# A change to a kernel

A Trainium2 kernel in raw Bass. Each change is traced through the code before it is run; then its result is given, and at the end why.

## The inputs

From the reference program:

~~~python
kernel_name = 'mk_conv_seq_d1_conv_nchw256_70c581'
~~~

The reference program's inputs, by name, type and shape:

~~~text
x: float32 [8, 256, 160, 160]
L0_conv_fusion_w: float32 [256, 1024]
L0_conv_fusion_b: float32 [256]
L0_conv_bn1_g: float32 [256]
L0_conv_bn1_b: float32 [256]
L0_conv_bn1_m: float32 [256]
L0_conv_bn1_v: float32 [256]
L0_conv_sa_w: float32 [1, 2, 7, 7]
L0_conv_ca_w1: float32 [16, 256]
L0_conv_ca_w2: float32 [256, 16]
L0_conv_proj_w: float32 [1024, 256]
L0_conv_proj_b: float32 [1024]
L0_conv_bn2_g: float32 [1024]
L0_conv_bn2_b: float32 [1024]
L0_conv_bn2_m: float32 [1024]
L0_conv_bn2_v: float32 [1024]
~~~

## The kernel

This version passes the check below.

~~~python
from contextlib import ExitStack
import concourse.bass as bass
from concourse import mybir
F32 = mybir.dt.float32
F32R = mybir.dt.float32r
BF16 = mybir.dt.bfloat16
ALU = mybir.AluOpType
ACT = mybir.ActivationFunctionType
AX = mybir.AxisListType
P = 128
EPS = 1e-5
ROWS = [5] * 16
EXTRA = 6
THIRD = 40
CPX = 800
class Slot:
    def __init__(self, k, tiles, lag, nt):
        self.k = k
        self.a = k < nt
        self.turn = 1 <= k <= nt
        self.c = lag <= k < nt + lag
        self.c_next = lag <= k + 1 < nt + lag
        self.load_next = k + 1 < nt
        self.load_second = k + 2 < nt
        self.b, self.t = divmod(k, tiles)
        self.u = k % 2
        self.kc = k - lag
        self.pc = self.kc % 2
        self.kn = self.kc + 1
        self.pn = self.kn % 2
        self.c_is_first = k == lag
        self.first_of_image = self.c and self.kc % tiles == 0
        self.next_is_first = self.c_next and self.kn % tiles == 0
        self.nb = self.b - 1
        self.phase = self.t if self.b >= 1 and self.t <= lag - tiles and self.nb < nt // tiles else None
def haar_block(nc, x, fusion_w, fusion_b, bn1_g, bn1_b, bn1_m, bn1_v, sa_w, ca_w1, ca_w2,
               proj_w, proj_b, bn2_g, bn2_b, bn2_m, bn2_v, out):
    B, C, H, W = x.shape
    H2, W2 = H // 2, W // 2
    CT = C // P
    TILES = len(ROWS)
    LAG = TILES + EXTRA
    NT = B * TILES
    RMAX = max(ROWS)
    PXM = RMAX * W2
    XPM = 4 * PXM
    NPX = H2 * W2
    RINGPX = 3 * THIRD * W2
    NCH = NPX // CPX
    HID = ca_w1.shape[0]
    OC = proj_w.shape[0]
    NB = OC // P
    KS = sa_w.shape[2]
    PAD = KS // 2
    HP = H2 + 2 * PAD
    NK = 2 * KS
    FIRST = [sum(ROWS[:t]) for t in range(TILES)]
    assert C == 2 * P and W2 == H2 <= P and sum(ROWS) == H2 == 2 * THIRD and PXM <= 512
    assert THIRD in FIRST and TILES % 2 == 0 and NPX % CPX == 0 and THIRD * W2 % CPX == 0 and NCH == 8
    x_v = x.rearrange("b (i p) h w -> b i p (h w)", p=P)
    out_v = out.rearrange("b (i p) h w -> b i p (h w)", p=P)
    sig_dram = nc.dram_tensor("sig_scratch", [1, NPX], F32, kind="Internal").ap()
    def px_of(k):
        return ROWS[k % TILES] * W2
    def ring_px(b, px, n):
        half, rest = divmod(px, THIRD * W2)
        at = (2 * b + half) % 3 * THIRD * W2 + rest
        return slice(at, at + n)
    def ring(k):
        b, t = divmod(k, TILES)
        return ring_px(b, FIRST[t] * W2, px_of(k))
    def dram(v, k, i):
        b, t = divmod(k, TILES)
        return v[b, i, :, 4 * FIRST[t] * W2:4 * (FIRST[t] + ROWS[t]) * W2]
    with ExitStack() as ctx:
        def sb(name, shape, dt=F32):
            return ctx.enter_context(nc.sbuf_tensor(name, shape, dt))
        def sem(name):
            return ctx.enter_context(nc.semaphore(name))
        fused = sb("fused", [P, CT, RINGPX])
        xin = sb("xin", [P, CT, XPM])
        x_hi = sb("x_hi", [P, CT, XPM], F32R)
        x_lo = sb("x_lo", [P, CT, XPM], F32R)
        xre = sb("xre", [P, 2, CT, XPM])
        wf_hi = sb("wf_hi", [P, CT, 4, C], F32R)
        wf_lo = sb("wf_lo", [P, CT, 4, C], F32R)
        wp_hi = sb("wp_hi", [P, CT, OC], F32R)
        wp_lo = sb("wp_lo", [P, CT, OC], F32R)
        y_hi = sb("y_hi", [P, 2, CT, PXM], F32R)
        y_lo = sb("y_lo", [P, 2, CT, PXM], F32R)
        relu = sb("relu", [P, 2, PXM])
        sd = sb("sd", [P, 2, 2 * PXM])
        cell = sb("cell", [P, XPM])
        mx = sb("mx", [P, 2, PXM])
        sm = sb("sm", [P, 2, PXM])
        sigb = sb("sigb", [P, 2, CPX])
        junk = sb("junk", [P, CPX], BF16)
        maps = sb("maps", [W2, 2, HP])
        band = sb("band", [W2, NK, W2])
        sig = sb("sig", [H2, W2])
        ident = sb("ident", [P, P])
        ones = sb("ones", [P, 2])
        eye_pad = sb("eye_pad", [W2, W2 + 2 * PAD])
        taps = sb("taps", [W2, NK * KS])
        mlp_w = sb("mlp_w", [P, 4, P])
        v1 = sb("v1", [P, 5, CT])
        v2 = sb("v2", [P, 5, NB])
        t1 = sb("t1", [P, 4, CT + NB])
        bias1 = t1[:, 3, 0:CT]
        bias2 = t1[:, 3, CT:CT + NB]
        nbias2 = sb("nbias2", [P, NB])
        both = sb("both", [P, 2, CT])
        part = sb("part", [P, 2, CT, NCH])
        pool = sb("pool", [P, CT, 2])
        hid = sb("hid", [P, 2])
        logit = sb("logit", [P, CT])
        ch = sb("ch", [P, CT])
        stage = xre[:, :, :, :].rearrange("p a b c -> p (a b c)")
        fw = stage[:, 0:CT * 4 * C].rearrange("p (t q c) -> p t q c", t=CT, q=4)
        fh = stage[:, 8 * C:8 * C + CT * 4 * C].rearrange("p (t q c) -> p t q c", t=CT, q=4)
        pw = stage[:, 16 * C:16 * C + NB * C].rearrange("p (t c) -> p t c", t=NB)
        tmp = cell[:, 0:4 * C].rearrange("p (q c) -> p q c", q=4)
        tmp2 = sigb[:, :, :].rearrange("p a b -> p (a b)")[:, 0:4 * C].rearrange("p (q c) -> p q c", q=4)
        m1 = mx[:, 0, 0:C]
        m2 = mx[:, 1, 0:CT * P].rearrange("p (t h) -> p t h", t=CT)
        pp = [ctx.enter_context(nc.psum_tensor(f"pp{j}", [P, 512], F32)) for j in range(4)]
        pf = [ctx.enter_context(nc.psum_tensor(f"pf{j}", [P, 512], F32)) for j in range(2)]
        pm = ctx.enter_context(nc.psum_tensor("pm", [P, 1024], F32))
        MEANS = 896
        w_landed = sem("w_landed")
        v_landed = sem("v_landed")
        mlp_landed = sem("mlp_landed")
        taps_landed = sem("taps_landed")
        m_zero = sem("m_zero")
        ident_ready = sem("ident_ready")
        pool_mem = sem("pool_mem")
        ones_ready = sem("ones_ready")
        var_ready = sem("var_ready")
        root_ready = sem("root_ready")
        dve_step = sem("dve_step")
        fh_ready = sem("fh_ready")
        pw_ready = sem("pw_ready")
        wf_psum = sem("wf_psum")
        wfhi_ready = sem("wfhi_ready")
        wflo_ready = sem("wflo_ready")
        wp_psum = sem("wp_psum")
        wphi_ready = sem("wphi_ready")
        wplo_ready = sem("wplo_ready")
        mlp_psum = sem("mlp_psum")
        mlp_ready = sem("mlp_ready")
        bias_ready = sem("bias_ready")
        band_pass = sem("band_pass")
        x_landed = [sem(f"x_landed{i}") for i in range(CT)]
        xhi_ready = [sem(f"xhi_ready{i}") for i in range(CT)]
        xlo_ready = [sem(f"xlo_ready{i}") for i in range(CT)]
        x_used0 = sem("x_used0")
        f_psum = sem("f_psum")
        f_ready = sem("f_ready")
        mx_ready = sem("mx_ready")
        sm_ready = sem("sm_ready")
        t_psum = sem("t_psum")
        map_ready = sem("map_ready")
        conv_psum = sem("conv_psum")
        sig_ready = sem("sig_ready")
        sig_stored = sem("sig_stored")
        sigb_landed = [sem(f"sigb_landed{p}") for p in range(2)]
        mult_done = sem("mult_done")
        csum_done = sem("csum_done")
        pool_ready = sem("pool_ready")
        hid_psum = sem("hid_psum")
        hid_ready = sem("hid_ready")
        logit_psum = sem("logit_psum")
        logit_ready = sem("logit_ready")
        ch_ready = sem("ch_ready")
        hi_ready = sem("hi_ready")
        lo_ready = sem("lo_ready")
        p_psum = sem("p_psum")
        r_ready = sem("r_ready")
        sd_ready = sem("sd_ready")
        cell_ready = sem("cell_ready")
        added_v = sem("added_v")
        added_p = sem("added_p")
        xre_landed = [[sem(f"xre_landed{p}{i}") for i in range(CT)] for p in range(2)]
        stored = [[sem(f"stored{p}{i}") for i in range(CT)] for p in range(2)]
        LL, LH, HL, HH = range(4)
        GATED = {1: (0, 1), 2: (2, 3), 3: (4, 5), 4: (6, 7)}
        LAST = LAG - TILES
        def need(eng, s, value):
            if value > 0:
                eng.wait_ge(s, value)
        slots = [Slot(k, TILES, LAG, NT) for k in range(NT + LAG)]
        def pairs(i, k):
            return xin[:, i, 0:4 * px_of(k)].rearrange("p (z w s) -> p s z w", w=W2, s=2)
        def halves(v, i, k):
            return v[:, i, 0:4 * px_of(k)].rearrange("p (s z w) -> p s z w", s=2, w=W2)
        def residual(eng, ops, kc, i, hand, added):
            g = 2 * kc + i
            n = 2 * px_of(kc)
            part_of = slice(hand * n, (hand + 1) * n)
            eng.wait_ge(xre_landed[kc % 2][i], 16 * (kc // 2 + 1))
            eng.wait_ge(cell_ready, 2 * (g + 1))
            x_part = xre[:, kc % 2, i, part_of]
            ops.tensor_tensor(x_part, x_part, cell[:, part_of], ALU.add).then_inc(added, 1)
        block = ctx.enter_context(nc.Block())
        @block.sync
        def _(sp):
            sp.dma_start(fw, fusion_w.rearrange("(t p) (q c) -> p t q c", p=P, q=4)).then_inc(w_landed, 16)
            with nc.allow_non_contiguous_dma(reason="per-channel vectors"):
                for i, v in enumerate((fusion_b, bn1_g, bn1_b, bn1_m, bn1_v)):
                    sp.dma_start(v1[:, i, :], v.rearrange("(t p) -> p t", p=P)).then_inc(v_landed, 16)
            for i in range(CT):
                sp.dma_start(xin[:, i, 0:4 * px_of(0)], dram(x_v, 0, i)).then_inc(x_landed[i], 16)
            with nc.allow_non_contiguous_dma(reason="per-channel vectors"):
                for i, v in enumerate((proj_b, bn2_g, bn2_b, bn2_m, bn2_v)):
                    sp.dma_start(v2[:, i, :], v.rearrange("(t p) -> p t", p=P)).then_inc(v_landed, 16)
            sp.dma_start(pw, proj_w.rearrange("(t p) c -> p t c", p=P)).then_inc(w_landed, 16)
            sp.wait_ge(m_zero, 2)
            sp.dma_start(m1[0:HID, :], ca_w1).then_inc(mlp_landed, 16)
            with nc.allow_non_contiguous_dma(reason="short rows"):
                sp.dma_start(m2[:, :, 0:HID], ca_w2.rearrange("(t p) h -> p t h", p=P)).then_inc(mlp_landed, 16)
            sp.dma_start(taps[:, :], sa_w.rearrange("o m y x -> o (m y x)").to_broadcast([W2, NK * KS])
                         ).then_inc(taps_landed, 16)
            def load_x(k, i):
                sp.wait_ge(xlo_ready[i], k)
                sp.dma_start(xin[:, i, 0:4 * px_of(k)], dram(x_v, k, i)).then_inc(x_landed[i], 16)
            def load_residual(kc, i):
                need(sp, stored[kc % 2][i], 16 * (kc // 2))
                sp.dma_start(xre[:, kc % 2, i, 0:4 * px_of(kc)], dram(x_v, kc, i)
                             ).then_inc(xre_landed[kc % 2][i], 16)
            def store(kc, i):
                sp.wait_ge(added_v, 2 * kc + i + 1)
                sp.wait_ge(added_p, 2 * kc + i + 1)
                sp.dma_start(dram(out_v, kc, i), xre[:, kc % 2, i, 0:4 * px_of(kc)]
                             ).then_inc(stored[kc % 2][i], 16)
            def load_sig(c):
                sp.dma_start(sigb[:, c % 2, :], sig_dram[:, c * CPX:(c + 1) * CPX].to_broadcast([P, CPX])
                             ).then_inc(sigb_landed[c % 2], 16)
            def reload(s, c):
                sp.wait_ge(mult_done, CT * (NCH * s.nb + c - 1))
                load_sig(c)
            def body(s):
                if s.phase == 1:
                    need(sp, mult_done, CT * NCH * s.nb)
                    sp.wait_ge(sig_ready, s.nb + 1)
                    sp.dma_start(sig_dram.rearrange("o (h w) -> (o h) w", w=W2), sig[:, :]
                                 ).then_inc(sig_stored, 16)
                    sp.wait_ge(sig_stored, 16 * (s.nb + 1))
                    load_sig(0)
                    load_sig(1)
                if s.load_second:
                    load_x(s.k + 2, 0)
                if s.c_next:
                    if s.kn == 0:
                        sp.wait_ge(wplo_ready, 4)
                        sp.wait_ge(wp_psum, 4)
                    load_residual(s.kn, 0)
                if s.phase in (2, 3, 4):
                    for c in GATED[s.phase]:
                        reload(s, c)
                if s.c and not s.c_is_first:
                    store(s.kc - 1, 1)
                if s.load_second:
                    load_x(s.k + 2, 1)
                if s.c_next:
                    load_residual(s.kn, 1)
                if s.c:
                    store(s.kc, 0)
            for i in range(CT):
                load_x(1, i)
            for s in slots:
                body(s)
            store(NT - 1, 1)
            for p in range(2):
                for i in range(CT):
                    sp.wait_ge(stored[p][i], 16 * (NT // 2))
        @block.gpsimd
        def _(gp):
            nc.gpsimd.memset(m1, 0.0).then_inc(m_zero, 1)
            nc.gpsimd.memset(mx[:, 1, 0:CT * P], 0.0).then_inc(m_zero, 1)
            nc.gpsimd.memset(ident[:, :], 0.0).then_inc(pool_mem, 1)
            nc.gpsimd.memset(eye_pad[:, :], 0.0).then_inc(pool_mem, 1)
            nc.gpsimd.memset(maps[:, :, :], 0.0).then_inc(ones_ready, 1)
            nc.gpsimd.memset(ones[:, :], 1.0).then_inc(ones_ready, 1)
            gp.wait_ge(pool_mem, 2)
            nc.gpsimd.affine_select(out=ident[:, :], in_=ident[:, :], compare_op=ALU.not_equal, fill=1.0,
                                    base=0, pattern=[[-1, P]], channel_multiplier=1).then_inc(ident_ready, 1)
            nc.gpsimd.affine_select(out=eye_pad[:, :], in_=eye_pad[:, :], compare_op=ALU.not_equal, fill=1.0,
                                    base=PAD, pattern=[[-1, W2 + 2 * PAD]], channel_multiplier=1
                                    ).then_inc(ident_ready, 1)
            def channel_sum(s):
                n = px_of(s.k)
                gp.wait_ge(f_ready, CT * (s.k + 1))
                gp.wait_ge(mx_ready, s.k + 1)
                need(gp, t_psum, s.k - 1)
                nc.gpsimd.tensor_tensor(sm[:, s.u, 0:n], fused[:, 0, ring(s.k)], fused[:, 1, ring(s.k)],
                                        ALU.add).then_inc(sm_ready, 1)
            def body(s):
                if s.c and not s.c_is_first:
                    if s.load_next:
                        gp.wait_ge(xlo_ready[0], s.k + 2)
                    residual(gp, nc.gpsimd, s.kc - 1, 1, 1, added_p)
                if s.a:
                    channel_sum(s)
                if s.c:
                    if s.load_next:
                        gp.wait_ge(xlo_ready[1], s.k + 2)
                    residual(gp, nc.gpsimd, s.kc, 0, 1, added_p)
            for s in slots:
                body(s)
            residual(gp, nc.gpsimd, NT - 1, 1, 1, added_p)
        @block.tensor
        def _(pe):
            pe.wait_ge(ident_ready, 1)
            pe.wait_ge(fh_ready, 8)
            for q in range(4):
                for i in range(CT):
                    for o in range(CT):
                        mm = pe.transpose(pp[q][:, (i * CT + o) * P:(i * CT + o + 1) * P],
                                          fh[:, o, q, i * P:(i + 1) * P], ident[:, :])
                mm.then_inc(wf_psum, 1)
            pe.wait_ge(pw_ready, 1)
            for q in range(4):
                bank = pf[q] if q < 2 else pm[:, (q - 2) * 512:(q - 1) * 512]
                for o in range(4):
                    mm = pe.transpose(bank[:, o * P:(o + 1) * P],
                                      pw[:, (q % 2) * 4 + o, (q // 2) * P:(q // 2 + 1) * P], ident[:, :])
                mm.then_inc(wp_psum, 1)
            pe.wait_ge(mlp_landed, 32)
            pe.wait_ge(wflo_ready, 1)
            for i in range(CT):
                pe.transpose(pp[0][:, i * P:(i + 1) * P], m1[:, i * P:(i + 1) * P], ident[:, :])
            for i in range(CT):
                mm = pe.transpose(pp[0][:, (CT + i) * P:(CT + i + 1) * P], m2[:, i, :], ident[:, :])
            mm.then_inc(mlp_psum, 1)
            pe.wait_ge(wflo_ready, 4)
            pe.wait_ge(wplo_ready, 4)
            pe.wait_ge(mlp_ready, 1)
            pe.wait_ge(ones_ready, 2)
            def project(s, i):
                g = 2 * s.kc + i
                n_px = px_of(s.kc)
                for n, j in enumerate((LH, LL, HH, HL)):
                    if j in (LH, HH):
                        need(pe, r_ready, 2 * g - 1 + n // 2)
                    else:
                        need(pe, sd_ready, 4 * g - 2 + n - 1)
                    cols = slice(j * C + i * P, j * C + (i + 1) * P)
                    for kt in range(CT):
                        for m, (w, y) in enumerate(((wp_hi, y_hi), (wp_lo, y_hi), (wp_hi, y_lo))):
                            mm = pe.matmul(pp[j][:, 0:n_px], w[:, kt, cols], y[:, s.pc, kt, 0:n_px],
                                           start=(kt == 0 and m == 0), stop=(kt == CT - 1 and m == 2))
                    mm.then_inc(p_psum, 1)
            def fusion(s, i):
                n_px = px_of(s.k)
                pe.wait_ge(xlo_ready[i], s.k + 1)
                xh, xl = (v[:, i, 0:4 * n_px].rearrange("p (s y e w) -> p s y e w", s=2, e=2, w=W2)
                          for v in (x_hi, x_lo))
                for q in range(4):
                    for o in range(CT):
                        if i == 0 and q == 0:
                            need(pe, f_ready, CT * (s.k - 1) + o + 1)
                        for m, (w, v) in enumerate(((wf_hi, xh), (wf_lo, xh), (wf_hi, xl))):
                            mm = pe.matmul(pf[o][:, 0:n_px].rearrange("p (y w) -> p y w", w=W2),
                                           w[:, i, q, o * P:(o + 1) * P], v[:, q % 2, :, q // 2, :],
                                           start=(i == 0 and q == 0 and m == 0),
                                           stop=(i == CT - 1 and q == 3 and m == 2))
                        if i == 0 and q == 3 and o == CT - 1:
                            mm.then_inc(x_used0, 1)
                        if i == CT - 1 and q == 3:
                            mm.then_inc(f_psum, 1)
            def turn(s):
                k = s.k - 1
                rows = ROWS[k % TILES]
                pe.wait_ge(mx_ready, k + 1)
                pe.wait_ge(sm_ready, k + 1)
                need(pe, map_ready, 2 * k)
                if s.phase == 1:
                    pe.wait_ge(sig_ready, s.nb + 1)
                if s.phase == LAST:
                    pe.wait_ge(logit_ready, s.nb + 1)
                for r in range(rows):
                    pe.transpose(pm[0:W2, r * P:(r + 1) * P], mx[:, k % 2, r * W2:(r + 1) * W2], ident[:, :])
                for r in range(rows):
                    mm = pe.matmul(pm[0:W2, MEANS + r:MEANS + r + 1], sm[:, k % 2, r * W2:(r + 1) * W2],
                                   ones[:, 0:1], start=True, stop=True)
                mm.then_inc(t_psum, 1)
            def body(s):
                if s.a:
                    fusion(s, 0)
                if s.phase == LAST:
                    pe.wait_ge(hid_ready, s.nb + 1)
                    for i in range(CT):
                        mm = pe.matmul(pm[:, 512 + 2 * i:514 + 2 * i], mlp_w[:, CT + i, :], hid[:, :],
                                       start=True, stop=True)
                    mm.then_inc(logit_psum, 1)
                    if s.a:
                        fusion(s, 1)
                    if s.turn:
                        turn(s)
                if s.c:
                    pe.wait_ge(lo_ready, CT * (s.kc + 1))
                    project(s, 0)
                if s.phase != LAST:
                    if s.turn:
                        turn(s)
                    if s.a:
                        fusion(s, 1)
                if s.c:
                    project(s, 1)
                if s.phase == 0:
                    pe.wait_ge(map_ready, 2 * s.k)
                    pe.wait_ge(band_pass, KS * NK)
                    for j in range(NK):
                        mm = pe.matmul(pm[0:H2, 0:W2], maps[:, j // KS, j % KS:j % KS + H2], band[:, j, :],
                                       start=(j == 0), stop=(j == NK - 1))
                    mm.then_inc(conv_psum, 1)
                if s.phase == LAST - 1:
                    pe.wait_ge(pool_ready, 2 * (s.nb + 1))
                    if s.turn:
                        pe.wait_ge(map_ready, 2 * s.k)
                    for i in range(CT):
                        mm = pe.matmul(pm[:, 0:2], mlp_w[:, i, :], pool[:, i, :],
                                       start=(i == 0), stop=(i == CT - 1))
                    mm.then_inc(hid_psum, 1)
            for s in slots:
                body(s)
        @block.scalar
        def _(act):
            def x_upper(k, i):
                act.wait_ge(x_landed[i], 16 * (k + 1))
                need(act, *((x_used0, k) if i == 0 else (f_psum, CT * k)))
                nc.scalar.activation(halves(x_hi, i, k), pairs(i, k), ACT.Copy).then_inc(xhi_ready[i], 1)
            act.wait_ge(var_ready, 2)
            nc.scalar.activation(t1[:, 1, :], t1[:, 0, :], ACT.Sqrt).then_inc(root_ready, 1)
            for q in range(4):
                act.wait_ge(wf_psum, q + 1)
                nc.scalar.activation(wf_hi[:, :, q, :], pp[q][:, :].rearrange("p (i o) -> p i o", i=CT),
                                     ACT.Copy).then_inc(wfhi_ready, 1)
            for i in range(CT):
                x_upper(0, i)
            for q in range(4):
                act.wait_ge(wp_psum, q + 1)
                bank = pf[q][:, :] if q < 2 else pm[:, (q - 2) * 512:(q - 1) * 512]
                nc.scalar.activation(wp_hi[:, q // 2, (q % 2) * 512:(q % 2 + 1) * 512], bank,
                                     ACT.Copy).then_inc(wphi_ready, 1)
            act.wait_ge(mlp_psum, 1)
            nc.scalar.activation(mlp_w[:, :, :].rearrange("p a b -> p (a b)"), pp[0][:, :],
                                 ACT.Copy).then_inc(mlp_ready, 1)
            act.wait_ge(bias_ready, 3)
            def relus(s, i):
                g = 2 * s.kc + i
                n_px = px_of(s.kc)
                for n, j in enumerate((LH, HH)):
                    act.wait_ge(p_psum, 4 * g + 1 + 2 * n)
                    need(act, sd_ready, 4 * g - 2 + 2 * n)
                    nc.scalar.activation(relu[:, n, 0:n_px], pp[j][:, 0:n_px], ACT.Relu,
                                         bias=bias2[:, j * CT + i:j * CT + i + 1]).then_inc(r_ready, 1)
            def chunk_means(s, c):
                act.wait_ge(mult_done, CT * (NCH * s.nb + c + 1))
                need(act, pool_ready, 2 * s.nb)
                for i in range(CT):
                    need(act, csum_done, CT * (NCH * s.nb + c) + i)
                    nc.scalar.activation(junk[:, :], fused[:, i, ring_px(s.nb, c * CPX, CPX)],
                                         ACT.Copy, scale=1.0 / NPX,
                                         accum_out=part[:, 0, i, c:c + 1]).then_inc(csum_done, 1)
            def upper(kc):
                n_px = px_of(kc)
                need(act, p_psum, 8 * (kc - 1))
                for i in range(CT):
                    nc.scalar.activation(y_hi[:, kc % 2, i, 0:n_px], fused[:, i, ring(kc)], ACT.Copy,
                                         scale=ch[:, i:i + 1]).then_inc(hi_ready, 1)
            def body(s):
                if s.phase == 1:
                    act.wait_ge(conv_psum, s.nb + 1)
                    need(act, sig_stored, 16 * s.nb)
                    nc.scalar.activation(sig[:, :], pm[0:H2, 0:W2], ACT.Sigmoid).then_inc(sig_ready, 1)
                if s.phase == LAST:
                    act.wait_ge(hid_psum, s.nb + 1)
                    nc.scalar.activation(hid[:, :], pm[:, 0:2], ACT.Relu).then_inc(hid_ready, 1)
                if s.load_next:
                    x_upper(s.k + 1, 0)
                if s.phase == LAST:
                    act.wait_ge(logit_ready, s.nb + 1)
                    nc.scalar.activation(ch[:, :], logit[:, :], ACT.Sigmoid).then_inc(ch_ready, 1)
                    act.wait_ge(ch_ready, s.nb + 1)
                    upper(s.kc)
                elif s.c:
                    relus(s, 0)
                if s.c_next and not s.next_is_first and s.phase != LAST:
                    upper(s.kn)
                for c in GATED.get(s.phase - 1, ()) if s.phase else ():
                    chunk_means(s, c)
                if s.a:
                    for o in range(CT):
                        act.wait_ge(f_psum, CT * s.k + o + 1)
                        nc.scalar.activation(fused[:, o, ring(s.k)], pf[o][:, 0:px_of(s.k)], ACT.Relu,
                                             bias=bias1[:, o:o + 1]).then_inc(f_ready, 1)
                if s.load_next:
                    x_upper(s.k + 1, 1)
                if s.phase == LAST:
                    relus(s, 0)
                    upper(s.kn)
                if s.c:
                    relus(s, 1)
            for s in slots:
                body(s)
        @block.vector
        def _(dve):
            steps = [0]
            def link(ins):
                steps[0] += 1
                ins.then_inc(dve_step, 1)
                dve.wait_ge(dve_step, steps[0])
            dve.wait_ge(v_landed, 160)
            nc.vector.tensor_scalar(t1[:, 0, 0:CT], v1[:, 4, :], EPS, None, ALU.add).then_inc(var_ready, 1)
            nc.vector.tensor_scalar(t1[:, 0, CT:], v2[:, 4, :], EPS, None, ALU.add).then_inc(var_ready, 1)
            dve.wait_ge(var_ready, 2)
            dve.wait_ge(root_ready, 1)
            link(nc.vector.reciprocal(t1[:, 2, :], t1[:, 1, :]))
            link(nc.vector.tensor_tensor(t1[:, 2, :], t1[:, 2, :], t1[:, 0, :], ALU.mult))
            link(nc.vector.scalar_tensor_tensor(t1[:, 1, :], t1[:, 1, :], 0.0, t1[:, 2, :], ALU.add, ALU.add))
            link(nc.vector.tensor_scalar(t1[:, 1, :], t1[:, 1, :], 0.5, None, ALU.mult))
            link(nc.vector.reciprocal(t1[:, 2, :], t1[:, 1, :]))
            for v, cols in ((v1, slice(0, CT)), (v2, slice(CT, CT + NB))):
                link(nc.vector.tensor_tensor(t1[:, 2, cols], t1[:, 2, cols], v[:, 1, :], ALU.mult))
                link(nc.vector.tensor_tensor(t1[:, 3, cols], v[:, 0, :], v[:, 3, :], ALU.subtract))
                link(nc.vector.tensor_tensor(t1[:, 3, cols], t1[:, 3, cols], t1[:, 2, cols], ALU.mult))
                link(nc.vector.tensor_tensor(t1[:, 3, cols], t1[:, 3, cols], v[:, 2, :], ALU.add))
            link(nc.vector.tensor_scalar(t1[:, 2, :], t1[:, 2, :], 0.5, None, ALU.mult))
            dve.wait_ge(w_landed, 16)
            for o in range(CT):
                w = tmp if o == 0 else tmp2
                link(nc.vector.tensor_scalar(w[:, :, :], fw[:, o, :, :], t1[:, 2, o:o + 1], None, ALU.mult))
                for j in range(2):
                    nc.vector.tensor_tensor(fw[:, o, 2 * j, :], w[:, 2 * j, :], w[:, 2 * j + 1, :], ALU.add)
                    ins = nc.vector.tensor_tensor(fw[:, o, 2 * j + 1, :], w[:, 2 * j, :], w[:, 2 * j + 1, :],
                                                  ALU.subtract)
                link(ins)
                for r in range(2):
                    nc.vector.tensor_tensor(fh[:, o, 2 * r, :], fw[:, o, r, :], fw[:, o, 2 + r, :], ALU.add
                                            ).then_inc(fh_ready, 1)
                    ins = nc.vector.tensor_tensor(fh[:, o, 2 * r + 1, :], fw[:, o, r, :], fw[:, o, 2 + r, :],
                                                  ALU.subtract)
                    ins.then_inc(fh_ready, 1)
            for q in range(4):
                dve.wait_ge(wfhi_ready, q + 1)
                nc.vector.tensor_tensor(wf_lo[:, :, q, :], pp[q][:, :].rearrange("p (i o) -> p i o", i=CT),
                                        wf_hi[:, :, q, :].bitcast(F32), ALU.subtract).then_inc(wflo_ready, 1)
            dve.wait_ge(w_landed, 32)
            for t in range(NB):
                ins = nc.vector.tensor_scalar(pw[:, t, :], pw[:, t, :], t1[:, 2, CT + t:CT + t + 1], None, ALU.mult)
            ins.then_inc(pw_ready, 1)
            link(nc.vector.tensor_scalar(bias2, bias2, 0.5, None, ALU.mult))
            nc.vector.tensor_scalar(nbias2[:, :], bias2, -1.0, None, ALU.mult).then_inc(bias_ready, 1)
            ll, hl = bias2[:, LL * CT:LL * CT + CT], bias2[:, HL * CT:HL * CT + CT]
            nc.vector.tensor_tensor(both[:, 0, :], ll, hl, ALU.add).then_inc(bias_ready, 1)
            nc.vector.tensor_tensor(both[:, 1, :], ll, hl, ALU.subtract).then_inc(bias_ready, 1)
            dve.wait_ge(bias_ready, 3)
            for q in range(4):
                dve.wait_ge(wphi_ready, q + 1)
                bank = pf[q][:, :] if q < 2 else pm[:, (q - 2) * 512:(q - 1) * 512]
                cols = slice((q % 2) * 512, (q % 2 + 1) * 512)
                nc.vector.tensor_tensor(wp_lo[:, q // 2, cols], bank, wp_hi[:, q // 2, cols].bitcast(F32),
                                        ALU.subtract).then_inc(wplo_ready, 1)
            def x_lower(k, i):
                dve.wait_ge(xhi_ready[i], k + 1)
                nc.vector.tensor_tensor(halves(x_lo, i, k), pairs(i, k), halves(x_hi, i, k).bitcast(F32),
                                        ALU.subtract).then_inc(xlo_ready[i], 1)
            for i in range(CT):
                x_lower(0, i)
            def bands(dx):
                for j in range(NK):
                    tap = taps[:, j * KS + dx:j * KS + dx + 1]
                    eye = eye_pad[:, dx:dx + W2]
                    if dx == 0:
                        ins = nc.vector.tensor_scalar(band[:, j, :], eye, tap, None, ALU.mult)
                    else:
                        if j == 0:
                            dve.wait_ge(band_pass, NK * dx)
                        ins = nc.vector.scalar_tensor_tensor(band[:, j, :], eye, tap, band[:, j, :],
                                                             ALU.mult, ALU.add)
                    ins.then_inc(band_pass, 1)
            def butterflies(s, i):
                g = 2 * s.kc + i
                n_px = px_of(s.kc)
                for n, j in enumerate((LL, HL)):
                    dve.wait_ge(p_psum, 4 * g + 2 + 2 * n)
                    dve.wait_ge(r_ready, 2 * g + 1 + n)
                    rows = sd[:, n, 0:2 * n_px].rearrange("p (y e w) -> p y e w", e=2, w=W2)
                    p = pp[j][:, 0:n_px].rearrange("p (y w) -> p y w", w=W2)
                    q = relu[:, n, 0:n_px].rearrange("p (y w) -> p y w", w=W2)
                    need(dve, cell_ready, 2 * g)
                    low = nbias2[:, j * CT + i:j * CT + i + 1]
                    nc.vector.scalar_tensor_tensor(rows[:, :, 0, :], p, low, q, ALU.max, ALU.add
                                                   ).then_inc(sd_ready, 1)
                    nc.vector.scalar_tensor_tensor(rows[:, :, 1, :], p, low, q, ALU.max, ALU.subtract
                                                   ).then_inc(sd_ready, 1)
            def cells(s, i):
                g = 2 * s.kc + i
                n_px = px_of(s.kc)
                dve.wait_ge(sd_ready, 4 * (g + 1))
                need(dve, added_v, g)
                need(dve, added_p, g)
                px = cell[:, 0:4 * n_px].rearrange("p (y w c) -> p y w c", w=W2, c=2)
                s0 = sd[:, 0, 0:2 * n_px].rearrange("p (y w) -> p y w", w=W2)
                s1 = sd[:, 1, 0:2 * n_px].rearrange("p (y w) -> p y w", w=W2)
                for c, op in enumerate((ALU.add, ALU.subtract)):
                    nc.vector.scalar_tensor_tensor(px[:, :, :, c], s0, both[:, c, i:i + 1], s1, ALU.add, op
                                                   ).then_inc(cell_ready, 1)
            def gate(s, c):
                dve.wait_ge(sigb_landed[c % 2], 16 * (NCH // 2 * s.nb + c // 2 + 1))
                if c == 0:
                    need(dve, pool_ready, 2 * s.nb)
                for i in range(CT):
                    f = fused[:, i, ring_px(s.nb, c * CPX, CPX)]
                    nc.vector.tensor_tensor_reduce(f, f, sigb[:, c % 2, :], 1.0, 0.0, ALU.mult, ALU.max,
                                                   part[:, 1, i, c:c + 1]).then_inc(mult_done, 1)
            def lower(kc):
                n_px = px_of(kc)
                for i in range(CT):
                    dve.wait_ge(hi_ready, CT * kc + i + 1)
                    nc.vector.scalar_tensor_tensor(y_lo[:, kc % 2, i, 0:n_px], fused[:, i, ring(kc)],
                                                   ch[:, i:i + 1], y_hi[:, kc % 2, i, 0:n_px].bitcast(F32),
                                                   ALU.mult, ALU.subtract).then_inc(lo_ready, 1)
            def channel_max(s):
                n_px = px_of(s.k)
                dve.wait_ge(f_ready, CT * (s.k + 1))
                need(dve, t_psum, s.k - 1)
                nc.vector.tensor_tensor(mx[:, s.u, 0:n_px], fused[:, 0, ring(s.k)], fused[:, 1, ring(s.k)],
                                        ALU.max).then_inc(mx_ready, 1)
            def spatial(s):
                t = (s.k - 1) % TILES
                rows = ROWS[t]
                at = slice(FIRST[t] + PAD, FIRST[t] + PAD + rows)
                dve.wait_ge(t_psum, s.k)
                nc.vector.tensor_reduce(maps[:, 1, at], pm[0:W2, 0:rows * P].rearrange("p (r c) -> p r c", r=rows),
                                        AX.X, ALU.max).then_inc(map_ready, 1)
                nc.vector.tensor_scalar(maps[:, 0, at], pm[0:W2, MEANS:MEANS + rows], 1.0 / C, None, ALU.mult
                                        ).then_inc(map_ready, 1)
            def body(s):
                ahead = s.phase == LAST
                if ahead:
                    if s.c and not s.c_is_first:
                        residual(dve, nc.vector, s.kc - 1, 1, 0, added_v)
                    dve.wait_ge(logit_psum, s.nb + 1)
                    nc.vector.tensor_reduce(logit[:, :], pm[:, 512:516].rearrange("p (i v) -> p i v", i=CT),
                                            AX.X, ALU.add).then_inc(logit_ready, 1)
                if s.load_next:
                    x_lower(s.k + 1, 0)
                if ahead:
                    lower(s.kc)
                if s.c and not ahead:
                    butterflies(s, 0)
                    if not s.c_is_first:
                        residual(dve, nc.vector, s.kc - 1, 1, 0, added_v)
                    cells(s, 0)
                if s.turn and not ahead:
                    spatial(s)
                if s.c_next and not s.next_is_first and not ahead:
                    lower(s.kn)
                if s.phase == LAST - 1:
                    dve.wait_ge(csum_done, CT * NCH * (s.nb + 1))
                    dve.wait_ge(mult_done, CT * NCH * (s.nb + 1))
                    nc.vector.tensor_reduce(pool[:, :, 0], part[:, 0, :, :], AX.X, ALU.add).then_inc(pool_ready, 1)
                    nc.vector.tensor_reduce(pool[:, :, 1], part[:, 1, :, :], AX.X, ALU.max).then_inc(pool_ready, 1)
                if s.a:
                    channel_max(s)
                if s.load_next:
                    x_lower(s.k + 1, 1)
                if ahead:
                    if s.turn:
                        spatial(s)
                    butterflies(s, 0)
                    cells(s, 0)
                    if s.c_next:
                        lower(s.kn)
                if s.c:
                    butterflies(s, 1)
                    residual(dve, nc.vector, s.kc, 0, 0, added_v)
                    cells(s, 1)
                if 1 <= s.k <= KS:
                    bands(s.k - 1)
                for c in GATED.get(s.phase, ()):
                    gate(s, c)
            dve.wait_ge(taps_landed, 16)
            dve.wait_ge(ident_ready, 2)
            for s in slots:
                body(s)
            residual(dve, nc.vector, NT - 1, 1, 0, added_v)
_INS = ["x"] + ["L0_conv_" + n for n in (
    "fusion_w", "fusion_b", "bn1_g", "bn1_b", "bn1_m", "bn1_v", "sa_w", "ca_w1", "ca_w2",
    "proj_w", "proj_b", "bn2_g", "bn2_b", "bn2_m", "bn2_v")]
def kernel(**inputs):
    import numpy as _np
    import concourse.bacc as _bacc
    from concourse import mybir as _mybir
    from concourse.bass_utils import run_bass_kernel_spmd as _run
    nc = _bacc.Bacc("TRN2", target_bir_lowering=False, num_devices=1, dynamic_dma_scratch_size=1024)
    arrays, args = {}, []
    for name in _INS:
        a = _np.ascontiguousarray(inputs[name])
        arrays[f"in_{name}_dram"] = a
        args.append(nc.dram_tensor(f"in_{name}_dram", a.shape, _mybir.dt.from_np(a.dtype), kind="ExternalInput").ap())
    shape = inputs["x"].shape
    args.append(nc.dram_tensor("out_0_dram", shape, _mybir.dt.float32, kind="ExternalOutput").ap())
    haar_block(nc, *args)
    r = _run(nc, [arrays], core_ids=[0])
    return r.results[0]["out_0_dram"]
~~~

## The check

Each version is built for the chip and then run in the instruction-level simulator with its race detector on. The run must end, and the outputs must be finite and agree with the reference within bounds. A version can fail by a data race, a semaphore race, a deadlock, NaN or inf, wrong values, a read of memory that it has not written, or a refusal by the build. The simulator fills memory that was never written with NaN and refuses most reads of bytes that still belong to an earlier tile.

## Change 1, to the kernel above

~~~diff
--- before.py
+++ after.py
@@ -79,11 +79,12 @@
             return ctx.enter_context(nc.semaphore(name))
         fused = sb("fused", [P, CT, RINGPX])
         xin = sb("xin", [P, CT, XPM])
-        x_hi = sb("x_hi", [P, CT, XPM], F32R)
-        x_lo = sb("x_lo", [P, CT, XPM], F32R)
+        x_hi = sb("x_hi", [P, XPM], F32R)
+        x_lo = sb("x_lo", [P, XPM], F32R)
         xre = sb("xre", [P, 2, CT, XPM])
-        wf_hi = sb("wf_hi", [P, CT, 4, C], F32R)
-        wf_lo = sb("wf_lo", [P, CT, 4, C], F32R)
+        wf_hi = sb("wf_hi", [P, 4, C], F32R)
+        wf_lo = sb("wf_lo", [P, 4, C], F32R)
+        wf = sb("wf", [P, 4, C])
         wp_hi = sb("wp_hi", [P, CT, OC], F32R)
         wp_lo = sb("wp_lo", [P, CT, OC], F32R)
         y_hi = sb("y_hi", [P, 2, CT, PXM], F32R)
@@ -151,8 +152,8 @@
         bias_ready = sem("bias_ready")
         band_pass = sem("band_pass")
         x_landed = [sem(f"x_landed{i}") for i in range(CT)]
-        xhi_ready = [sem(f"xhi_ready{i}") for i in range(CT)]
-        xlo_ready = [sem(f"xlo_ready{i}") for i in range(CT)]
+        xhi_ready = sem("xhi_ready")
+        xlo_ready = sem("xlo_ready")
         x_used0 = sem("x_used0")
         f_psum = sem("f_psum")
         f_ready = sem("f_ready")
@@ -189,10 +190,10 @@
             if value > 0:
                 eng.wait_ge(s, value)
         slots = [Slot(k, TILES, LAG, NT) for k in range(NT + LAG)]
-        def pairs(i, k):
-            return xin[:, i, 0:4 * px_of(k)].rearrange("p (z w s) -> p s z w", w=W2, s=2)
-        def halves(v, i, k):
-            return v[:, i, 0:4 * px_of(k)].rearrange("p (s z w) -> p s z w", s=2, w=W2)
+        def pairs(k):
+            return xin[:, 0, 0:4 * px_of(k)].rearrange("p (z w s) -> p s z w", w=W2, s=2)
+        def halves(v, k):
+            return v[:, 0:4 * px_of(k)].rearrange("p (s z w) -> p s z w", s=2, w=W2)
         def residual(eng, ops, kc, i, hand, added):
             g = 2 * kc + i
             n = 2 * px_of(kc)
@@ -221,7 +222,7 @@
             sp.dma_start(taps[:, :], sa_w.rearrange("o m y x -> o (m y x)").to_broadcast([W2, NK * KS])
                          ).then_inc(taps_landed, 16)
             def load_x(k, i):
-                sp.wait_ge(xlo_ready[i], k)
+                sp.wait_ge(*((xlo_ready, k) if i == 0 else (f_psum, CT * k)))
                 sp.dma_start(xin[:, i, 0:4 * px_of(k)], dram(x_v, k, i)).then_inc(x_landed[i], 16)
             def load_residual(kc, i):
                 need(sp, stored[kc % 2][i], 16 * (kc // 2))
@@ -259,14 +260,14 @@
                         reload(s, c)
                 if s.c and not s.c_is_first:
                     store(s.kc - 1, 1)
-                if s.load_second:
-                    load_x(s.k + 2, 1)
+                if s.load_next and s.k > 0:
+                    load_x(s.k + 1, 1)
                 if s.c_next:
                     load_residual(s.kn, 1)
                 if s.c:
                     store(s.kc, 0)
-            for i in range(CT):
-                load_x(1, i)
+            load_x(1, 0)
+            load_x(1, 1)
             for s in slots:
                 body(s)
             store(NT - 1, 1)
@@ -297,13 +298,13 @@
             def body(s):
                 if s.c and not s.c_is_first:
                     if s.load_next:
-                        gp.wait_ge(xlo_ready[0], s.k + 2)
+                        gp.wait_ge(xlo_ready, s.k + 2)
                     residual(gp, nc.gpsimd, s.kc - 1, 1, 1, added_p)
                 if s.a:
                     channel_sum(s)
                 if s.c:
-                    if s.load_next:
-                        gp.wait_ge(xlo_ready[1], s.k + 2)
+                    if s.c_next and not s.next_is_first:
+                        gp.wait_ge(lo_ready, CT * (s.kn + 1))
                     residual(gp, nc.gpsimd, s.kc, 0, 1, added_p)
             for s in slots:
                 body(s)
@@ -327,12 +328,14 @@
                 mm.then_inc(wp_psum, 1)
             pe.wait_ge(mlp_landed, 32)
             pe.wait_ge(wflo_ready, 1)
+            pe.wait_ge(wfhi_ready, 2)
             for i in range(CT):
                 pe.transpose(pp[0][:, i * P:(i + 1) * P], m1[:, i * P:(i + 1) * P], ident[:, :])
             for i in range(CT):
                 mm = pe.transpose(pp[0][:, (CT + i) * P:(CT + i + 1) * P], m2[:, i, :], ident[:, :])
             mm.then_inc(mlp_psum, 1)
             pe.wait_ge(wflo_ready, 4)
+            pe.wait_ge(wfhi_ready, 8)
             pe.wait_ge(wplo_ready, 4)
             pe.wait_ge(mlp_ready, 1)
             pe.wait_ge(ones_ready, 2)
@@ -350,23 +353,30 @@
                             mm = pe.matmul(pp[j][:, 0:n_px], w[:, kt, cols], y[:, s.pc, kt, 0:n_px],
                                            start=(kt == 0 and m == 0), stop=(kt == CT - 1 and m == 2))
                     mm.then_inc(p_psum, 1)
-            def fusion(s, i):
+            def fusion_split(s):
                 n_px = px_of(s.k)
-                pe.wait_ge(xlo_ready[i], s.k + 1)
-                xh, xl = (v[:, i, 0:4 * n_px].rearrange("p (s y e w) -> p s y e w", s=2, e=2, w=W2)
+                pe.wait_ge(xlo_ready, s.k + 1)
+                xh, xl = (v[:, 0:4 * n_px].rearrange("p (s y e w) -> p s y e w", s=2, e=2, w=W2)
                           for v in (x_hi, x_lo))
                 for q in range(4):
                     for o in range(CT):
-                        if i == 0 and q == 0:
+                        if q == 0:
                             need(pe, f_ready, CT * (s.k - 1) + o + 1)
                         for m, (w, v) in enumerate(((wf_hi, xh), (wf_lo, xh), (wf_hi, xl))):
                             mm = pe.matmul(pf[o][:, 0:n_px].rearrange("p (y w) -> p y w", w=W2),
-                                           w[:, i, q, o * P:(o + 1) * P], v[:, q % 2, :, q // 2, :],
-                                           start=(i == 0 and q == 0 and m == 0),
-                                           stop=(i == CT - 1 and q == 3 and m == 2))
-                        if i == 0 and q == 3 and o == CT - 1:
-                            mm.then_inc(x_used0, 1)
-                        if i == CT - 1 and q == 3:
+                                           w[:, q, o * P:(o + 1) * P], v[:, q % 2, :, q // 2, :],
+                                           start=(q == 0 and m == 0), stop=False)
+                mm.then_inc(x_used0, 1)
+            def fusion_plain(s):
+                n_px = px_of(s.k)
+                pe.wait_ge(x_landed[1], 16 * (s.k + 1))
+                v = xin[:, 1, 0:4 * n_px].rearrange("p (y e w s) -> p s y e w", s=2, e=2, w=W2)
+                for q in range(4):
+                    for o in range(CT):
+                        mm = pe.matmul(pf[o][:, 0:n_px].rearrange("p (y w) -> p y w", w=W2),
+                                       wf[:, q, o * P:(o + 1) * P], v[:, q % 2, :, q // 2, :],
+                                       start=False, stop=(q == 3))
+                        if q == 3:
                             mm.then_inc(f_psum, 1)
             def turn(s):
                 k = s.k - 1
@@ -386,7 +396,7 @@
                 mm.then_inc(t_psum, 1)
             def body(s):
                 if s.a:
-                    fusion(s, 0)
+                    fusion_split(s)
                 if s.phase == LAST:
                     pe.wait_ge(hid_ready, s.nb + 1)
                     for i in range(CT):
@@ -394,7 +404,7 @@
                                        start=True, stop=True)
                     mm.then_inc(logit_psum, 1)
                     if s.a:
-                        fusion(s, 1)
+                        fusion_plain(s)
                     if s.turn:
                         turn(s)
                 if s.c:
@@ -404,7 +414,7 @@
                     if s.turn:
                         turn(s)
                     if s.a:
-                        fusion(s, 1)
+                        fusion_plain(s)
                 if s.c:
                     project(s, 1)
                 if s.phase == 0:
@@ -426,18 +436,17 @@
                 body(s)
         @block.scalar
         def _(act):
-            def x_upper(k, i):
-                act.wait_ge(x_landed[i], 16 * (k + 1))
-                need(act, *((x_used0, k) if i == 0 else (f_psum, CT * k)))
-                nc.scalar.activation(halves(x_hi, i, k), pairs(i, k), ACT.Copy).then_inc(xhi_ready[i], 1)
+            def x_upper(k):
+                act.wait_ge(x_landed[0], 16 * (k + 1))
+                need(act, x_used0, k)
+                nc.scalar.activation(halves(x_hi, k), pairs(k), ACT.Copy).then_inc(xhi_ready, 1)
             act.wait_ge(var_ready, 2)
             nc.scalar.activation(t1[:, 1, :], t1[:, 0, :], ACT.Sqrt).then_inc(root_ready, 1)
             for q in range(4):
                 act.wait_ge(wf_psum, q + 1)
-                nc.scalar.activation(wf_hi[:, :, q, :], pp[q][:, :].rearrange("p (i o) -> p i o", i=CT),
-                                     ACT.Copy).then_inc(wfhi_ready, 1)
-            for i in range(CT):
-                x_upper(0, i)
+                nc.scalar.activation(wf_hi[:, q, :], pp[q][:, 0:C], ACT.Copy).then_inc(wfhi_ready, 1)
+                nc.scalar.activation(wf[:, q, :], pp[q][:, C:2 * C], ACT.Copy).then_inc(wfhi_ready, 1)
+            x_upper(0)
             for q in range(4):
                 act.wait_ge(wp_psum, q + 1)
                 bank = pf[q][:, :] if q < 2 else pm[:, (q - 2) * 512:(q - 1) * 512]
@@ -478,7 +487,7 @@
                     act.wait_ge(hid_psum, s.nb + 1)
                     nc.scalar.activation(hid[:, :], pm[:, 0:2], ACT.Relu).then_inc(hid_ready, 1)
                 if s.load_next:
-                    x_upper(s.k + 1, 0)
+                    x_upper(s.k + 1)
                 if s.phase == LAST:
                     act.wait_ge(logit_ready, s.nb + 1)
                     nc.scalar.activation(ch[:, :], logit[:, :], ACT.Sigmoid).then_inc(ch_ready, 1)
@@ -495,8 +504,6 @@
                         act.wait_ge(f_psum, CT * s.k + o + 1)
                         nc.scalar.activation(fused[:, o, ring(s.k)], pf[o][:, 0:px_of(s.k)], ACT.Relu,
                                              bias=bias1[:, o:o + 1]).then_inc(f_ready, 1)
-                if s.load_next:
-                    x_upper(s.k + 1, 1)
                 if s.phase == LAST:
                     relus(s, 0)
                     upper(s.kn)
@@ -543,9 +550,9 @@
                                                   ALU.subtract)
                     ins.then_inc(fh_ready, 1)
             for q in range(4):
-                dve.wait_ge(wfhi_ready, q + 1)
-                nc.vector.tensor_tensor(wf_lo[:, :, q, :], pp[q][:, :].rearrange("p (i o) -> p i o", i=CT),
-                                        wf_hi[:, :, q, :].bitcast(F32), ALU.subtract).then_inc(wflo_ready, 1)
+                dve.wait_ge(wfhi_ready, 2 * q + 2)
+                nc.vector.tensor_tensor(wf_lo[:, q, :], pp[q][:, 0:C], wf_hi[:, q, :].bitcast(F32),
+                                        ALU.subtract).then_inc(wflo_ready, 1)
             dve.wait_ge(w_landed, 32)
             for t in range(NB):
                 ins = nc.vector.tensor_scalar(pw[:, t, :], pw[:, t, :], t1[:, 2, CT + t:CT + t + 1], None, ALU.mult)
@@ -562,12 +569,11 @@
                 cols = slice((q % 2) * 512, (q % 2 + 1) * 512)
                 nc.vector.tensor_tensor(wp_lo[:, q // 2, cols], bank, wp_hi[:, q // 2, cols].bitcast(F32),
                                         ALU.subtract).then_inc(wplo_ready, 1)
-            def x_lower(k, i):
-                dve.wait_ge(xhi_ready[i], k + 1)
-                nc.vector.tensor_tensor(halves(x_lo, i, k), pairs(i, k), halves(x_hi, i, k).bitcast(F32),
-                                        ALU.subtract).then_inc(xlo_ready[i], 1)
-            for i in range(CT):
-                x_lower(0, i)
+            def x_lower(k):
+                dve.wait_ge(xhi_ready, k + 1)
+                nc.vector.tensor_tensor(halves(x_lo, k), pairs(k), halves(x_hi, k).bitcast(F32),
+                                        ALU.subtract).then_inc(xlo_ready, 1)
+            x_lower(0)
             def bands(dx):
                 for j in range(NK):
                     tap = taps[:, j * KS + dx:j * KS + dx + 1]
@@ -646,7 +652,7 @@
                     nc.vector.tensor_reduce(logit[:, :], pm[:, 512:516].rearrange("p (i v) -> p i v", i=CT),
                                             AX.X, ALU.add).then_inc(logit_ready, 1)
                 if s.load_next:
-                    x_lower(s.k + 1, 0)
+                    x_lower(s.k + 1)
                 if ahead:
                     lower(s.kc)
                 if s.c and not ahead:
@@ -665,8 +671,6 @@
                     nc.vector.tensor_reduce(pool[:, :, 1], part[:, 1, :, :], AX.X, ALU.max).then_inc(pool_ready, 1)
                 if s.a:
                     channel_max(s)
-                if s.load_next:
-                    x_lower(s.k + 1, 1)
                 if ahead:
                     if s.turn:
                         spatial(s)
~~~

### Trace

1. The diff in order.
- `x_hi`, `x_lo`, `wf_hi`, `wf_lo` lose their channel-tile axis, and a new F32 `wf [P, 4, C]` appears.
- `xhi_ready` and `xlo_ready` become single semaphores.
- `pairs` and `halves` serve only tile 0.
- `load_x(k, 1)` waits on `f_psum >= 2k` and is issued one slot later. The preamble calls both `load_x(1, ·)`.
- Pool's second pacing wait becomes `lo_ready`.
- PE waits on `wfhi_ready` 2 and 8. `fusion` splits into `fusion_split` (F32R, i=0) and `fusion_plain` (F32, i=1, reading `xin` directly).
- ACT writes both `wf_hi` and `wf` from `pp[q]`, and the second `x_upper` goes.
- DVE waits `2q+2`, and the second `x_lower` goes.

2. Weights. The transposes put (i, o) at column `(i * CT + o) * P`, with CT=2 and C=256. So i=0 fills 0:256 and i=1 fills 256:512. `wf_hi[:, q, :]` takes `pp[q][:, 0:C]` and `wf[:, q, :]` takes `C:2 * C`, each 256 wide. Output half o is then `o*P:(o+1)*P` in both. `wf` is written in full for q=0..3, and `pe.wait_ge(wfhi_ready, 8)` precedes its first read. The bytes and names match.

3. Do ACT and DVE meet in one `pp` bank? ACT makes two increments per q, in order. DVE waits for 2, 4, 6, 8, so both ACT reads of `pp[q]` are finished when DVE reads it, and ACT is then on `pp[q+1]` or later banks. PE reuses `pp[0]` only after `wflo_ready >= 1` and `wfhi_ready >= 2`. Later writes come after `wflo_ready >= 4`. No conflict in these banks.

4. Operand and layout of `fusion_plain`. The old order was (s z w) with z=(y e). The new view is `"p (y e w s) -> p s y e w"`, indexed by `q % 2` for s and `q // 2` for e. It gives [P, 5, 80] = 400 columns with step 2 elements along w. The destination is `pf[o][:, 0:400]`, which is 1600 bytes of a 2 KiB bank. Both operands are F32, and the PSUM result is fp32. The Trainium skill, "TensorE: Matmul & The Clock Gate", allows a moving operand of 128×512 for all dtypes. The stride costs time only. `xin` comes from DMA as F32 and is never read as F32R, so no rounding is owed.

5. Accumulation flags. `start` is true at q=0, m=0 for each o, in its own bank `pf[o]`. Everything in the plain half has `start=False` and `stop` at q=3. Between the halves PE writes `pp` and `pm` only, so no other `start` clears the written-bits of `pf[o]`. The sum is the hi/lo product for i=0 plus the full fp32 product for i=1, which is no less accurate than before.

6. Is `xin[:, 1]` overwritten while PE still reads it? `fusion_plain(k-1)` increments `f_psum` twice at q=3, reaching 2k after the last matmul. `load_x(k, 1)` waits for 2k. The same skill page says that matmuls complete in program order, so all reads are finished. For k=1 the value is 2, for k=2 it is 4, for the last tile it is 2(NT-1). The load then raises `x_landed[1]` to 16(k+1). PE waits for exactly that, and the prior load was already awaited, so no two loads share the count in flight.

7. Is every tile loaded once? Tile 0 comes from the initial loop. Tile 1 half 1 comes from the preamble. `s.load_next and s.k > 0` gives k+1 = 2..NT-1. Half 0 gets 2..NT-1 from `load_second`, plus tile 1 in the preamble. Complete.

8. Single-buffered `x_hi` and `x_lo`. `x_upper(k+1)` waits `x_used0 >= k+1`, incremented on the last matmul of `fusion_split(k)`, after both o. `x_lower(k+1)` follows `xhi_ready >= k+2`, so it inherits that. `load_x(k, 0)` waits `xlo_ready >= k`, which is after DVE's read and hence after ACT's. All three orders hold.

9. Could SP's new position deadlock? The preamble's `load_x(1, 1)` needs `fusion_plain(0)`. PE needs weights, MLP and `ones`: SP has issued the DMAs of the weights and the MLP earlier, and `ones` comes from a Pool memset. `taps` is issued earlier too. In slot k SP waits for `f_psum` 2(k+1), which needs `fusion_plain(k)`, whose load SP issued in slot k-1 (or the preamble). PE before that runs `project(s, 0)`, which needs `butterflies` and `relus`. `cells(s, 0)` needs the residuals of kc-1, whose xre loads were issued in slot k-2 or earlier in slot k-1. DVE `residual(kc, 0)` uses a load from slot k-1 as well. The load of (kc, 1), issued after the wait in slot k-1, is needed only in slot k+1. No cycle.

10. Middle case, k=22 (phase 6, LAG=22, kc=0). PE runs `fusion_split`, logits, then `fusion_plain(22)`. Its load was issued by SP in slot 21 after `f_psum >= 44`. ACT reaches `f_psum` after `upper(0)`, which needs only `ch_ready`. It then does `relus(s, 0)` and `upper(1)`. This closes.

11. Pool's new wait, `lo_ready >= 2*(kn+1)`. It is made when `c_next` and not `next_is_first`. DVE performs `lower(s.kn)` on just those slots: before `channel_max` normally, after `cells(s, 0)` in the LAST slot. DVE needs this Pool residual only at `cells(s, 1)`, which comes after both places. At k=22, `lower(0)` gives 2 and `lower(1)` gives 4, the value awaited. At k=37, kn=16 is first and the wait is skipped. In the final slot `c_next` is false. No cycle, and only DVE increments the semaphore.

12. Which orders went with the removed waits? PE no longer learns of DVE's late slot k-1 work through `xlo_ready[1]`. `turn` has `mx_ready`, `sm_ready` and `map_ready`; the conv has `map_ready`; hid has `pool_ready` and, with a turn, `map_ready`; logits have `hid_ready`. `fused` reuse: `lower` of tile t runs three slots before ACT overwrites it at tile t+8 of the next image (for t < 8; for t >= 8 at tile t-8 of the image after that). PE's `lo_ready` wait before `project`, then `f_psum`, carries that order. Pool reads of `fused` precede gates through `sm_ready`, the conv and `sig_ready`. `cell` and `xre` rest on `added_*` and `stored`. Nothing hung on the removed links.

13. Space. Per partition the split x pair shrinks by 12800 bytes and the split weights by 8192, against 4096 for `wf`. The total falls.

14. Weighing. No fault was found. The riskiest new access is PE's direct read of `xin[:, 1]` against the next DMA into it. It is closed by `sp.wait_ge(*((xlo_ready, k) if i == 0 else (f_psum, CT * k)))` together with `pe.wait_ge(x_landed[1], 16 * (s.k + 1))`. What is left is a builder rule on mixing F32R and F32 in one group, on which the Trainium skill does not say. The forecast is a pass.

Verdict before the run: it passes the check (chance of passing: 88 in 100).

### Result

The version passed the check. It also gave the right result on a Trainium2 chip.

## Why change 1 passed

A near version failed with a data race:

~~~text
PsumBankConflict: PSUM bank conflict (core 0): DVE READ(pp0) and the earlier Activation READ(pp0) both use PSUM bank 0, partitions 0-31, and nothing orders them: the earlier instruction is Activation instruction #3 and engine DVE is only synchronized with Activation instructions through #2.
Prior Instruction I-17333 : ACT Activation out=[dt.float32@wf_set:[[1024, 128], [1, 256]]] in=[dt.float32@pp0_set+256:[[512, 128], [1, 256]], 0, 1, 0] func=ActivationFunctionType.Copy  update:S[wfhi_ready]++1
[cut]
~~~

From that version to this one:

~~~diff
--- before.py
+++ after.py
@@ -551,5 +551,5 @@
                     ins.then_inc(fh_ready, 1)
             for q in range(4):
-                dve.wait_ge(wfhi_ready, 2 * q + 1)
+                dve.wait_ge(wfhi_ready, 2 * q + 2)
                 nc.vector.tensor_tensor(wf_lo[:, q, :], pp[q][:, 0:C], wf_hi[:, q, :].bitcast(F32),
                                         ALU.subtract).then_inc(wflo_ready, 1)
~~~

Splitting the weight copy makes ACT read each bank `pp[q]` twice. The first copy takes `pp[q][:, 0:C]` into `wf_hi`, the second takes `pp[q][:, C:2 * C]` into `wf`, and each increments `wfhi_ready`. DVE then reads `pp[q][:, 0:C]` for `wf_lo`. Its data need only the first copy, so a wait for `2 * q + 1` looks sufficient.

The bank needs more. `dve.wait_ge(wfhi_ready, 2 * q + 2)` gives 2, 4, 6, 8, which puts DVE behind both ACT reads of the bank.

The near version waited for `2 * q + 1`. Its message names DVE READ(pp0) against Activation instruction #3, whose input is `pp0_set+256` with 256 columns, while DVE was synchronized only through #2. Counting ACT's code, #1 is the Sqrt, #2 the `wf_hi` copy and #3 the `wf` copy for q=0. The two reads touch disjoint columns and still conflict.

The deciding rule is in the message, and the Trainium skill's PSUM page agrees: two engines may not access one bank and quadrant at once, reads against reads included.

The later reuse of the input buffer also holds: `load_x(k, 1)` waits for `f_psum` at `CT * k`, reached only after `fusion_plain(k-1)` has read `xin[:, 1]`.

The trace in hindsight. The forecast was right. Step 3 decided it: it counted two increments per q and DVE waits of 2, 4, 6, 8, exactly the order the near version lacks. Step 6 closed the reuse of `xin[:, 1]`.

Step 9 is false in "issued in slot k-2 or earlier in slot k-1": `load_residual(s.kn, i)` in slot k-2 has kn = kc-1, so both loads of tile kc-1 are issued in slot k-2.

Step 12 is false for tile 0 in "runs three slots before": `lower(0)` runs in slot 22 and the overwrite comes in slot 24, two slots later; tile 1 has three. Neither slip opens a fault.

The pass settles the doubt in step 14 about F32R and F32 matmuls in one accumulation group.

To carry over. When one copy out of a PSUM bank is split into two on the same engine, check that another engine's wait on that bank counts both copies, even if it needs only the first one's data and all accesses are reads.
